# A change to a kernel

A Trainium2 kernel in raw Bass. Each change is traced through the code before it is run; then its result is given, and at the end why.

## The inputs

From the reference program:

~~~python
kernel_name = 'mk_decoder_postln_d2_seqx_r8_3d9e60'
~~~

The reference program's inputs, by name, type and shape:

~~~text
x: float32 [4, 256, 256]
ctx_2048: float32 [4, 256, 256]
L0_attn_Wq: float32 [256, 2048]
L0_attn_Wk: float32 [256, 2048]
L0_attn_Wv: float32 [256, 2048]
L0_attn_Wo: float32 [2048, 256]
L0_xattn_decay: float32 [1, 16, 1]
L0_ffn_norm_w: float32 [256]
L0_ffn_gate_w: float32 [32, 256]
L0_ffn_w13: float32 [32, 256, 256]
L0_ffn_w2: float32 [32, 128, 256]
L0_ffn_shared_gate_w: float32 [256, 128]
L0_ffn_shared_up_w: float32 [256, 128]
L0_ffn_shared_down_w: float32 [128, 256]
L1_attn_w_q: float32 [256, 2048]
L1_attn_w_kv: float32 [256, 1024]
L1_attn_w_dense: float32 [2048, 256]
L1_xattn_Wi: float32 [768, 16]
L1_xattn_bi: float32 [16]
L1_xattn_Wf: float32 [768, 16]
L1_xattn_bf: float32 [16]
L1_xattn_ln_scale: float32 [256]
L1_ffn_gate_weight: float32 [64, 256]
L1_ffn_inv_mapping: int32 [8, 8]
L1_ffn_mask_up_W: float32 [8, 256, 8]
L1_ffn_gate_W: float32 [8, 176, 256]
L1_ffn_gate_qa: float32 [8, 8, 8, 256]
L1_ffn_gate_qb: float32 [8, 8, 176, 8]
L1_ffn_gate_scale: float32 [8, 176]
L1_ffn_up_W: float32 [8, 176, 256]
L1_ffn_up_qa: float32 [8, 8, 8, 256]
L1_ffn_up_qb: float32 [8, 8, 176, 8]
L1_ffn_up_scale: float32 [8, 176]
L1_ffn_down_W: float32 [8, 256, 176]
L1_ffn_down_qa: float32 [8, 8, 8, 176]
L1_ffn_down_qb: float32 [8, 8, 256, 8]
L1_ffn_down_scale: float32 [8, 256]
L1_ffn_sh_gate_W: float32 [352, 256]
L1_ffn_sh_up_W: float32 [352, 256]
L1_ffn_sh_down_W: float32 [256, 352]
~~~

## The kernel

This version passes the check below. Parts that the changes do not touch are left out, as marked.

~~~python
from contextlib import ExitStack
import concourse.bass as bass
from concourse import mybir
import numpy as np
P = 128
B, S, D = 4, 256, 256
T = B * S
NT = T // P
DC = D // P
QT = S // P
HALF = T // 2
H, HD = 16, 128
# ... lines 13 to 22 left out
AX = mybir.AxisListType.X
# ... lines 24 to 29 left out
class Memory:
# ... lines 31 to 37 left out
    def sem(self, name):
        if not self.sems:
            self.stack.callback(self.clear)
        self.sems.append(self.nc.alloc_semaphore(name=name))
# ... lines 42 to 46 left out
def product(pe, out, left, right, start=True, stop=True):
    pe.matmul(out, left[0], right[1], start=start, stop=False)
    pe.matmul(out, left[0], right[0], start=False, stop=False)
    return pe.matmul(out, left[1], right[0], start=False, stop=stop)
# ... lines 51 to 55 left out
class NormState:
# ... lines 57 to 75 left out
    def squares(self, act, tile):
        act.wait_ge(self.centred, tile + 1)
        at_least(act, self.squared, tile - 1)
        act.activation(self.sq[:, tile % 2, :], self.t[:, tile, :], ACT.Square, bias=self.nmean[:, tile:tile + 1],
                       accum_out=self.ssq[:, tile:tile + 1]).then_inc(self.squared, 1)
# ... lines 81 to 87 left out
    def apply(self, dve, tile):
        dve.wait_ge(self.rstd_done, tile + 1)
        dve.tensor_scalar(self.k.x[:, tile, :], self.t[:, tile, :], self.nmean[:, tile:tile + 1],
                          self.rstd[:, tile:tile + 1], ALU.add, ALU.mult).then_inc(self.normed, 1)
class WideNormState(NormState):
    LEAST, UNIT, MOST = 1e-15, 2.0 ** -64, 1e9
    def __init__(self, m, k, tag):
# ... lines 95 to 105 left out
        self.step = m.sem(f"{tag}_step")
        self.steps = 0
    def mean(self, dve, tile, eps=LN_EPS):
        one = slice(tile, tile + 1)
        super().mean(dve, tile)
        dve.wait_ge(self.centred, tile + 1)
        dve.tensor_scalar(self.t[:, tile, :], self.t[:, tile, :], self.nmean[:, one], None, ALU.add
                          ).then_inc(self.shifted, 1)
        dve.wait_ge(self.shifted, tile + 1)
        dve.tensor_reduce(self.amax[:, one], self.t[:, tile, :], AX, ALU.max, apply_absolute_value=True
                          ).then_inc(self.peaked, 1)
        dve.wait_ge(self.peaked, tile + 1)
        dve.tensor_scalar(self.scaled[:, one], self.amax[:, one], self.LEAST, None, ALU.max).then_inc(self.peaked_, 1)
        dve.tensor_scalar(self.reach[:, one], self.amax[:, one], self.UNIT, self.MOST, ALU.mult, ALU.min
                          ).then_inc(self.reached, 1)
        dve.wait_ge(self.peaked_, tile + 1)
        dve.reciprocal(self.inv[:, one], self.scaled[:, one]).then_inc(self.inverted, 1)
        dve.wait_ge(self.reached, tile + 1)
        dve.tensor_tensor(self.reach2[:, one], self.reach[:, one], self.reach[:, one], ALU.mult)
        dve.wait_ge(self.inverted, tile + 1)
        dve.tensor_scalar(self.eps_part[:, one], self.inv[:, one], self.inv[:, one], eps, ALU.mult, ALU.mult
                          ).then_inc(self.prepared, 1)
    def squares(self, act, tile):
        act.wait_ge(self.inverted, tile + 1)
        at_least(act, self.squared, tile - 1)
        act.activation(self.sq[:, tile % 2, :], self.t[:, tile, :], ACT.Square, scale=self.inv[:, tile:tile + 1],
                       accum_out=self.ssq[:, tile:tile + 1]).then_inc(self.squared, 1)
    def power(self, pool, tile):
        one = slice(tile, tile + 1)
        def chain(ins):
            self.steps += 1
            ins.then_inc(self.step, 1)
            pool.wait_ge(self.step, self.steps)
        pool.wait_ge(self.prepared, tile + 1)
        pool.wait_ge(self.squared, tile + 1)
        chain(pool.tensor_scalar(self.var[:, one], self.ssq[:, one], 1.0 / D, self.eps_part[:, one], ALU.mult, ALU.add))
        chain(pool.tensor_tensor(self.rstd[:, one], self.var[:, one], self.k.minus_half[:, 0:1], ALU.pow))
        chain(pool.tensor_scalar(self.ok[:, one], self.reach2[:, one], self.ssq[:, one], 1.0, ALU.mult, ALU.is_lt))
        chain(pool.tensor_tensor(self.factor[:, one], self.rstd[:, one], self.ok[:, one], ALU.mult))
        pool.tensor_tensor(self.scaled[:, one], self.factor[:, one], self.inv[:, one], ALU.mult
                           ).then_inc(self.rstd_done, 1)
    def apply(self, dve, tile):
        dve.wait_ge(self.rstd_done, tile + 1)
        dve.tensor_scalar(self.k.x[:, tile, :], self.t[:, tile, :], self.scaled[:, tile:tile + 1], None, ALU.mult
                          ).then_inc(self.normed, 1)
class Attend:
    PROBS = 4
    TURN, MIX, KEEP = 2, 3, 4
    def __init__(self, m, k, tag, spare):
# ... lines 155 to 163 left out
        self.mix_ps = m.ps(f"{tag}_mix_ps", [P, 2, 512])
# ... lines 165 to 172 left out
        self.mixed_kept = m.sem(f"{tag}_mixed_kept")
    def scores(self, pe, n, b, q, key):
        r, k = b % 2, self.k
        at_least(pe, self.exped, n - 1)
        diagonals = self.score_ps[:, r, :].rearrange("p (a s) -> p a s", a=2)[:, :, 0:P]
        pe.matmul(diagonals, k.ident_bf[:, :], k.mask_bf[:, :].rearrange("p (a s) -> p a s", a=2), start=True,
                  stop=False, skip_group_check=True)
        pe.matmul(self.score_ps[:, r, 0:P], q(0, P), key(0, P), start=False, stop=True, skip_group_check=True)
        pe.matmul(self.score_ps[:, r, P:P + S], q(P, S), key(0, S), start=False, stop=True, skip_group_check=True
                  ).then_inc(self.scored, 1)
# ... lines 183 to 190 left out
    def mix(self, pe, n, b, v):
        r = b % 2
        pe.wait_ge(self.turned_kept, n + 1)
        at_least(pe, self.mixed_kept, n - 1)
        pe.matmul(self.mix_ps[:, r, 0:S], v(0), self.probsT[:, r, 0:S], start=True, stop=False, skip_group_check=True)
        pe.matmul(self.mix_ps[:, r, P:S], v(1), self.probsT[:, r, S:CAUSAL], start=False, stop=True,
# ... lines 197 to 215 left out
        dve.wait_ge(self.inverted, n + 1)
        dve.tensor_scalar(self.probs[:, b, 0:P], self.probs[:, b, 0:P], self.rtotal[:, b, 0:1], None, ALU.mult)
        dve.tensor_scalar(self.probs[:, b, P:P + S], self.probs[:, b, P:P + S], self.rtotal[:, b, 1:2], None,
                          ALU.mult).then_inc(self.normed, 1)
    def keep_turned(self, act, n, b):
        act.wait_ge(self.turned, n + 1)
        at_least(act, self.mixed, n - 1)
        act.activation(self.probsT[:, b % 2, :], self.turn_ps[:, b % 2, 0:CAUSAL], ACT.Copy).then_inc(self.turned_kept, 1)
    def mixed_out(self, b, head):
        return self.k.ctxT[:, bass.ds(head, 1), b * S:(b + 1) * S].rearrange("p a s -> p (a s)")
# ... lines 226 to 234 stand in the diff
        ROT = 4
        w = m.sb("a0_w", [P, 2, 3, DC, HD])
        w_p = Parts(m, "a0_w", [P, 2, 2, DC, HD])
        x_h, x_l = m.sb("a0_x_h", [P, DC, T], F32R), m.sb("a0_x_l", [P, DC, T], F32R)
        qk = m.sb("a0_qk", [P, 2, 2, T])
        v = m.sb("a0_v", [P, 2, NT, HD])
        by_cos = k.h[:, :, :].rearrange("p t d -> p (t d)").rearrange("p (r s) -> p r s", r=ROT)
        swapped = k.hT[:, :, :].rearrange("p c t -> p (c t)").rearrange("p (r s) -> p r s", r=ROT)
        by_sin = m.sb("a0_by_sin", [P, 2, HALF])
        proj_ps = m.ps("a0_proj_ps", [P, 2, 512])
        at = Attend(m, k, "a0", k.y)
        squared = m.sem("a0_squared")
        x_high, x_low = m.sem("a0_x_high"), m.sem("a0_x_low")
        w_high, w_low = m.sem("a0_w_high"), m.sem("a0_w_low")
# ... lines 249 to 268 left out
        with nc.Block() as block:
            @block.sync
            def _(sp):
                def load(h, par):
                    at_least(sp, v_proj, 2 * (h - 2) + 2)
                    for n, name in enumerate(("L0_attn_Wq", "L0_attn_Wk", "L0_attn_Wv")):
                        sp.dma_start(w[:, par, n], I[name][:, bass.ds(h * HD, HD)].rearrange("(c p) d -> p c d", p=P)
# ... lines 276 to 283 left out
            def _(pe):
                def project(h, pair, par, c):
# ... lines 286 to 288 left out
                    else:
                        pe.wait_ge(w_low, 2 * h + PIECE[what] + 1)
                    if isinstance(h, int) and h == 0:
                        pe.wait_ge(x_low, DC * (half + 1))
# ... lines 293 to 297 left out
                    if what == "v":
                        for t in range(NT // 2):
                            for kc in range(DC):
                                last = pe.matmul(proj_ps[:, c % 2, t * HD:(t + 1) * HD],
                                                 k.xT[:, kc, half * HALF + t * P:half * HALF + (t + 1) * P],
                                                 w[:, par, 2, kc, :], start=kc == 0, stop=kc == DC - 1)
                        last.then_inc(v_proj, 1)
                    else:
                        tokens = slice(half * HALF, (half + 1) * HALF)
                        for kc in range(DC):
                            last = product(pe, proj_ps[:, c % 2, :], w_p[:, par, PIECE[what], kc, :],
# ... lines 309 to 317 left out
                def emit(h, pair, par, first, last, ahead):
                    for b in range(B):
                        if b % 2 == 0:
                            pe.wait_ge(rotated, 4 * h + b + 2)
                        at.scores(pe, 4 * h + b, b, lambda i, j: qk[:, par, 0, b * S + i:b * S + j],
# ... lines 323 to 326 left out
                        if b >= at.TURN or not first:
# ... lines 328 to 330 left out
                        elif not first:
# ... lines 332 to 339 left out
            def _(dve):
# ... lines 341 to 352 left out
                for half in range(2):
                    tokens = slice(half * HALF, (half + 1) * HALF)
                    for kc in range(DC):
                        dve.wait_ge(x_high, DC * half + kc + 1)
                        dve.tensor_tensor(x_l[:, kc, tokens], k.xT[:, kc, tokens], x_h[:, kc, tokens], ALU.subtract
                                          ).then_inc(x_low, 1)
# ... lines 359 to 369 left out
                def emit(h, pair, par, first, last, ahead):
                    for b in range(B):
# ... lines 372 to 377 left out
                        if b or not first:
# ... lines 379 to 382 left out
            def _(pool):
# ... lines 384 to 395 left out
                def cut_low(h, par):
                    for piece in range(2):
                        pool.wait_ge(w_high, 2 * h + piece + 1)
                        pool.tensor_tensor(w_p.l[:, par, piece], w[:, par, piece], w_p.h[:, par, piece], ALU.subtract
                                           ).then_inc(w_low, 1)
                cut_low(0, 0)
# ... lines 402 to 404 left out
                cut_low(1, 1)
                def emit(h, pair, par, first, last, ahead):
                    if ahead:
                        cut_low(h + 2, par)
# ... lines 409 to 413 left out
            def _(act):
                def keep_v(h, par, c):
                    half = CHUNKS[c][1]
                    act.wait_ge(v_proj, 2 * h + NV[c])
                    act.activation(v[:, par, half * (NT // 2):(half + 1) * (NT // 2), :].rearrange("p t d -> p (t d)"),
                                   proj_ps[:, c % 2, :], ACT.Copy).then_inc(v_kept, 1)
                def cut_high(h, pair, par):
                    act.wait_ge(w_in[par], 48 * (pair + 1))
                    at_least(act, v_proj, 2 * (h - 1))
                    for piece in range(2):
                        act.activation(w_p.h[:, par, piece], w[:, par, piece], ACT.Copy).then_inc(w_high, 1)
                act.wait_ge(k.x_loaded, k.x_loads)
                for half in range(2):
                    tokens = slice(half * HALF, (half + 1) * HALF)
                    for kc in range(DC):
                        act.activation(x_h[:, kc, tokens], k.xT[:, kc, tokens], ACT.Copy).then_inc(x_high, 1)
# ... lines 430 to 464 left out
def layer0_tail(nc, k, I):
    PAIRS = NT // 2
    with ExitStack() as stack:
# ... lines 468 to 496 left out
        step = m.sem("r_step")
# ... lines 498 to 510 left out
        with nc.Block() as block:
# ... lines 512 to 585 left out
            def _(dve):
                n = [0]
                def chain(ins):
                    n[0] += 1
                    ins.then_inc(step, 1)
                    dve.wait_ge(step, n[0])
# ... lines 592 to 678 left out
            def _(act):
                for t2 in range(PAIRS):
                    act.wait_ge(r_turned, t2 + 1)
                    act.activation(r1[:, 2 * t2:2 * t2 + 2, :].rearrange("p t d -> p (t d)"),
                                   turn_ps[:, t2 % 2, :], ACT.Copy).then_inc(r_kept, 1)
# ... lines 684 to 744 left out
def layer0_experts(nc, k, I):
    RING = 4
    with ExitStack() as stack:
# ... lines 748 to 762 left out
        w_high, w_low = m.sem("e_w_high"), m.sem("e_w_low")
# ... lines 764 to 771 left out
        with nc.Block() as block:
            @block.sync
            def _(sp):
                def load(e, r):
# ... lines 776 to 778 left out
                    at_least(sp, w_low, e - RING + 1)
# ... lines 780 to 789 left out
                def emit(rnd, first, last):
                    for r in range(RING):
# ... lines 792 to 796 left out
                        if not first or r >= 2:
# ... lines 798 to 812 left out
            def _(pool):
                def cut_low(e, r):
                    pool.wait_ge(w_high, e + 1)
                    pool.tensor_tensor(w13_p.l[:, r], w13[:, r], w13_p.h[:, r], ALU.subtract).then_inc(w_low, 1)
                with pool.Fori(0, E0 // RING) as rnd:
                    for r in range(RING):
                        cut_low(RING * rnd + r, r)
            def rounds(eng, emit, peeled=1, beside=None):
                for rnd in range(peeled):
                    emit(rnd, rnd == 0, False)
                if beside:
                    beside(eng, k, I)
# ... lines 825 to 828 left out
            def _(pe):
# ... lines 830 to 837 left out
                def up(e, r, rnd):
                    pe.wait_ge(w_low, e + 1)
                    pe.wait_ge(rowsT_low, e + 1)
                    at_least(pe, act_done, e - 1)
                    for j in range(2):
                        for c in range(DC):
                            last = product(pe, up_ps[:, r % 2, j * CAP:(j + 1) * CAP],
# ... lines 845 to 856 left out
                def emit(rnd, first, last):
                    for r in range(RING):
# ... lines 859 to 862 left out
                        if not (first and r == 0):
# ... lines 864 to 867 left out
            def _(act):
                def keep_rows(e, r):
                    act.wait_ge(turned, e + 1)
                    at_least(act, up_done, e - 1)
                    act.activation(rowsT.h[:, r % 2, :], turn_ps[:, r % 2, :], ACT.Copy).then_inc(rowsT_high, 1)
                def cut_high(e, r, rnd):
                    act.wait_ge(w_in[r], 16 * (rnd + 1))
                    at_least(act, up_done, e - RING + 1)
                    act.activation(w13_p.h[:, r], w13[:, r], ACT.Copy).then_inc(w_high, 1)
                cut_high(0, 0, 0)
                keep_rows(0, 0)
                cut_high(1, 1, 0)
                def emit(rnd, first, last):
                    for r in range(RING):
# ... lines 882 to 884 left out
                        if not (last and r >= RING - 2):
                            cut_high(e + 2, (r + 2) % RING, rnd + (r >= RING - 2))
# ... lines 887 to 889 left out
                rounds(act, emit, beside=layer1_prefetch)
            @block.vector
            def _(dve):
# ... lines 893 to 897 left out
                def rows_low(e, r):
                    dve.wait_ge(rowsT_high, e + 1)
                    dve.tensor_tensor(rowsT.l[:, r % 2, :], turn_ps[:, r % 2, :], rowsT.h[:, r % 2, :], ALU.subtract
                                      ).then_inc(rowsT_low, 1)
                rows_low(0, 0)
                def emit(rnd, first, last):
                    for r in range(RING):
# ... lines 905 to 911 left out
                        if not (first and r == 0):
# ... lines 913 to 915 left out
def norm_tail(block, k, ln, turn_ps, turned, extra_pe=None, pe_after=None, act_after=None, act_first=None):
# ... lines 917 to 919 left out
    def _(act):
        if act_first:
            act_first(act)
        for t in range(NT + LAG + 1):
            if t < NT:
                ln.squares(act, t)
            u = t - LAG - 1
            if u >= 0:
                act.wait_ge(turned, u + 1)
                act.activation(k.xT[:, :, u * P:(u + 1) * P],
                               turn_ps[:, u % 2, 0:D].rearrange("p (c s) -> p c s", c=DC), ACT.Copy
                               ).then_inc(k.xT_ready, 1)
# ... lines 932 to 936 left out
    def _(pe):
        if extra_pe:
            extra_pe(pe)
        for t in range(NT):
            pe.wait_ge(ln.normed, t + 1)
            if t >= 2:
                pe.wait_ge(k.xT_ready, base + t - 1)
# ... lines 944 to 946 left out
            if pe_after and t:
                pe.wait_ge(k.xT_ready, base + t)
                pe_after(pe, t - 1)
        if pe_after:
            pe.wait_ge(k.xT_ready, base + NT)
# ... lines 952 to 954 left out
KV = GROUPS * HD
def layer1_prefetch(act, k, I):
    act.dma_start(k.w_kv[:, :, :], I["L1_attn_w_kv"].rearrange("(c p) e -> p c e", p=P)).then_inc(k.kv_in, 16)
def layer1_loads(sp, k, I):
    sp.dma_start(k.wo1[:, :, :], I["L1_attn_w_dense"].rearrange("(h p) d -> p h d", p=P)).then_inc(k.wo1_in, 16)
    for c in range(DC):
        sp.dma_start(k.cT[:, c, :], I["ctxT"][c * P:(c + 1) * P, :]).then_inc(k.ctx1_in, 16)
    for dst, name in k.loads1:
        sp.dma_start(dst, I[name]).then_inc(k.ctx1_in, 16)
def layer1_attention(nc, k, I):
    UNITS = B * H
    STEPS = 2 * H
    with ExitStack() as stack:
        m = Memory(nc, stack)
# ... lines 969 to 975 stand in the diff
        fetched = k.fetched
        part = m.sem("a1_part")
        w_in = [m.sem("a1_w_in0"), m.sem("a1_w_in1")]
        w_high, w_low = m.sem("a1_w_high"), m.sem("a1_w_low")
        x_low = m.sem("a1_x_low")
# ... lines 981 to 1002 stand in the diff
                for step in range(STEPS):
                    at_least(sp, w_low, step - 1)
                    head = step % H
                    sp.dma_start(w[:, step % 2], I["L1_attn_w_q"][:, head * HD:(head + 1) * HD
                                                                  ].rearrange("(c p) d -> p c d", p=P)
                                 ).then_inc(w_in[step % 2], 16)
                    if step == 6:
                        layer1_loads(sp, k, I)
                    if step == 20:
                        sp.wait_ge(job_kept, number["k", 7] + 1)
                        sp.dma_start(k.spread_w, I["spread"]).then_inc(k.spread_in, 16)
                sp.wait_ge(at.turned, UNITS)
# ... lines 1015 to 1017 left out
            def _(pool):
                def gather(t):
                    for j in range(TOP0):
                        pool.indirect_dma_start(got(t, j), None, k.out_slots[:, :],
                                                bass.IndirectOffsetOnAxis(k.from_slot[:, t, j:j + 1], 0)
                                                ).then_inc(fetched[t], 16)
                def cut_low(step):
                    pool.wait_ge(w_high, step + 1)
                    pool.tensor_tensor(w_p.l[:, step % 2], w[:, step % 2], w_p.h[:, step % 2], ALU.subtract
                                       ).then_inc(w_low, 1)
                gather(0)
                gather(1)
                ln.power(pool, 0)
                gather(2)
# ... lines 1032 to 1039 stand in the diff
                gather(5)
                cut_low(3)
                ln.power(pool, 4)
                gather(6)
                cut_low(4)
                cut_low(5)
                gather(7)
                ln.power(pool, 5)
                cut_low(6)
                cut_low(7)
                ln.power(pool, 6)
                cut_low(8)
                cut_low(9)
                ln.power(pool, 7)
                for step in range(10, STEPS):
                    cut_low(step)
            @block.tensor
            def _(pe):
                def job(kind, which):
                    i = number[kind, which]
                    out = job_ps[:, i % 2, :]
                    at_least(pe, job_kept, i - 1)
                    if kind == "x":
                        pe.wait_ge(ln.normed, which + 1)
                        for c in range(DC):
                            last = pe.transpose(out[:, c * P:(c + 1) * P], k.x[:, which, c * P:(c + 1) * P],
                                                k.ident[:, :])
                    elif kind == "v":
                        pe.wait_ge(k.xT_ready, xT_base + which + 1)
                        if which == 0:
                            pe.wait_ge(k.kv_in, 16)
# ... lines 1071 to 1076 stand in the diff
                        for c in range(DC):
                            last = pe.matmul(out, k.w_kv[:, c, g * HD:(g + 1) * HD],
                                             k.xT[:, c, half * HALF:(half + 1) * HALF], start=c == 0, stop=c == DC - 1)
                    else:
                        half = which // H
                        pe.wait_ge(w_low, which + 1)
                        pe.wait_ge(x_low, 4 * half + 4)
                        for c in range(DC):
                            last = product(pe, out, w_p[:, which % 2, c, :], x_p[:, c, half * HALF:(half + 1) * HALF],
                                           c == 0, c == DC - 1)
                    last.then_inc(job_done, 1)
                def mix(u):
                    step, head, b = of(u)
                    g = head // HPG
                    at.mix(pe, u, u % 4, lambda j: v[:, 2 * b + j, g * HD:(g + 1) * HD])
                for one in first:
# ... lines 1093 to 1103 stand in the diff
                    if u >= at.TURN:
                        at.turn(pe, u - at.TURN, (u - at.TURN) % 4)
                    if u >= at.MIX:
                        mix(u - at.MIX)
                at.turn(pe, UNITS - 2, (UNITS - 2) % 4)
                mix(UNITS - 3)
                at.turn(pe, UNITS - 1, (UNITS - 1) % 4)
                mix(UNITS - 2)
                mix(UNITS - 1)
            @block.vector
            def _(dve):
                parts = [0]
                def add(t):
                    dve.wait_ge(fetched[t], TOP0 * 16)
                    for j in range(TOP0 - 1):
                        dve.scalar_tensor_tensor(k.y[:, t, :], got(t, j), k.weight[:, t, j:j + 1], k.y[:, t, :],
                                                 ALU.mult, ALU.add).then_inc(part, 1)
                        parts[0] += 1
                        dve.wait_ge(part, parts[0])
                    dve.scalar_tensor_tensor(ln.t[:, t, :], got(t, TOP0 - 1), k.weight[:, t, TOP0 - 1:TOP0],
# ... lines 1124 to 1148 stand in the diff
                        ln.apply(dve, APPLY[u])
                    if u in LOW:
                        low(LOW[u])
# ... lines 1152 to 1158 stand in the diff
                    i = number[kind, which]
                    from_ = job_ps[:, i % 2, :]
                    act.wait_ge(job_done, i + 1)
                    if kind == "x":
                        cells = slice(which * P, (which + 1) * P)
                        both = from_[:, 0:D].rearrange("p (c s) -> p c s", c=DC)
                        act.activation(k.xT[:, :, cells], both, ACT.Copy).then_inc(k.xT_ready, 1)
# ... lines 1166 to 1199 stand in the diff
                        ln.squares(act, SQUARE[u])
                at.keep_turned(act, UNITS - 2, (UNITS - 2) % 4)
                at.keep_turned(act, UNITS - 1, (UNITS - 1) % 4)
def layer1_project(nc, k, I):
    with ExitStack() as stack:
        m = Memory(nc, stack)
        y_ps = m.ps("p1_y_ps", [P, 2, 512])
        turn_ps = m.ps("p1_turn_ps", [P, 2, 512])
        ln = NormState(m, k, "ln_d")
        projected = m.sem("p1_projected")
        c_high, c_low = m.sem("p1_c_high"), m.sem("p1_c_low")
        turned = m.sem("p1_turned")
        with nc.Block() as block:
# ... lines 1213 to 1220 left out
            def high(act):
                act.wait_ge(k.spread_in, 16)
                act.activation(k.spread[:, :, :, :, :].rearrange("p a b c r -> p (a b c r)"), k.spread_w, ACT.Copy)
                act.wait_ge(k.ctx1_in, k.ctx1_loads)
                for c in range(DC):
                    act.activation(k.c_p.h[:, c, :], k.cT[:, c, :], ACT.Copy).then_inc(c_high, 1)
            @block.vector
            def _(dve):
                for c in range(DC):
                    dve.wait_ge(c_high, c + 1)
                    dve.tensor_tensor(k.c_p.l[:, c, :], k.cT[:, c, :], k.c_p.h[:, c, :], ALU.subtract
                                      ).then_inc(c_low, 1)
                for t in range(NT):
# ... lines 1234 to 1237 left out
                    if t >= LAG:
                        ln.apply(dve, t - LAG)
                for t in range(NT - LAG, NT):
                    ln.apply(dve, t)
# ... lines 1242 to 1246 left out
LH, LW = 16, 16
# ... lines 1248 to 1254 left out
def layer1_gates(nc, k, I):
    with ExitStack() as stack:
# ... lines 1257 to 1264 left out
        x_p = Parts(m, "g_x", [P, DC, T])
# ... lines 1266 to 1268 left out
        x_high, x_low = m.sem("g_x_high"), m.sem("g_x_low")
        stacked, kept_a, kept_v = m.sem("g_stacked"), m.sem("g_kept_a"), m.sem("g_kept_v")
        gates = m.sem("g_gates")
        step = m.sem("g_step")
# ... lines 1273 to 1283 left out
        with nc.Block() as block:
            @block.tensor
            def _(pe):
                pe.wait_ge(k.ctx1_in, k.ctx1_loads)
                pe.wait_ge(k.xT_ready, k.xT_count)
                for ps, w in ((f_ps, k.w_f), (i_ps, k.w_i)):
                    for b in range(B):
                        for c in range(GATE_K):
                            moving = k.xT if c < DC else k.cT
# ... lines 1293 to 1296 left out
                for n in range(4 * STACKS):
# ... lines 1298 to 1300 left out
                    if n == 2 * STACKS:
                        pe.wait_ge(x_low, DC)
                    tokens = slice(half * HALF, (half + 1) * HALF)
                    whole = x_p if of_x else k.c_p
# ... lines 1305 to 1308 left out
                for n, (rows, done) in enumerate(((g, g_done), (least, least_done))):
                    pe.wait_ge(done, 1)
# ... lines 1311 to 1315 left out
            def _(act):
                act.wait_ge(k.spread_in, 16)
                act.wait_ge(k.xT_ready, k.xT_count)
                for c in range(DC):
                    act.activation(x_p.h[:, c, :], k.xT[:, c, :], ACT.Copy).then_inc(x_high, 1)
# ... lines 1321 to 1324 left out
                act.activation(e[:, :], mag[:, :], ACT.Exp, scale=-1.0).then_inc(e_done, 1)
                act.wait_ge(e_done, 1)
                act.activation(ln1[:, :], e[:, :], ACT.Ln, bias=1.0).then_inc(ln_done, 1)
                for n in BY_ACT:
                    act.wait_ge(stacked, n + 1)
                    act.activation(stack_of(k, n), st_ps[:, n % 4, :], ACT.Copy
# ... lines 1331 to 1334 left out
            def _(dve):
                n = [0]
                def chain(ins):
                    n[0] += 1
                    ins.then_inc(step, 1)
                    dve.wait_ge(step, n[0])
                for c in range(DC):
                    dve.wait_ge(x_high, c + 1)
                    dve.tensor_tensor(x_p.l[:, c, :], k.xT[:, c, :], x_p.h[:, c, :], ALU.subtract).then_inc(x_low, 1)
                dve.wait_ge(f_biased, 1)
                dve.wait_ge(ln_done, 1)
                chain(dve.scalar_tensor_tensor(logf[:, :], f[:, :], 0.0, ln1[:, :], ALU.min, ALU.subtract))
# ... lines 1347 to 1349 left out
                dve.scalar_tensor_tensor(g[:, :], i_ps[:, 0:S], k.b_i[:, 0:1], F[:, :], ALU.add, ALU.subtract
# ... lines 1351 to 1356 left out
                with nc.allow_low_precision("the rest goes to the next part"):
                    chain(dve.tensor_copy(parts[:, 0, :], nM[:, :]))
                    chain(dve.tensor_tensor(left[:, :], nM[:, :], parts[:, 0, :], ALU.subtract))
                    chain(dve.tensor_copy(parts[:, 1, :], left[:, :]))
                    chain(dve.tensor_tensor(left2[:, :], left[:, :], parts[:, 1, :], ALU.subtract))
# ... lines 1362 to 1384 left out
def layer1_lstm(nc, k, I):
# ... lines 1386 to 1391 left out
    with ExitStack() as stack:
# ... lines 1393 to 1419 left out
        step = m.sem("l_step")
        var_done = m.sem("l_var_done")
        rstd_done = m.sem("l_rstd_done")
        STEPS = 11
        AT_HEAD = {9: (0, 1, 2, 3), 10: (4,), 11: (5, 6), 12: (7,), 13: (8,), 14: (9,)}
        with nc.Block() as block:
# ... lines 1426 to 1497 left out
            def _(act):
                def keep_hT(G):
                    act.wait_ge(mixed, G + 1)
                    at_least(act, turned, G - 1)
                    act.activation(hT[:, G % 2, :], hT_ps[:, 0:S], ACT.Copy).then_inc(hT_kept, 1)
# ... lines 1503 to 1531 left out
            def _(dve):
# ... lines 1533 to 1542 left out
                def group_norm(b, i):
                    heads = slice(ROWS * b, ROWS * b + LH)
                    after(b, i)
                    if i == 0:
                        dve.wait_ge(raw_kept, GROUPS_B * (b + 1))
                        done = dve.scalar_tensor_tensor(rnorm[:, :, :], raw[:, :, :, LW], -1.0, raw[:, :, :, LW],
                                                        ALU.mult, ALU.max)
                    elif i == 1:
                        done = dve.tensor_tensor(norm[:, :, :], rnorm[:, :, :], k.least[:, :, heads], ALU.max)
                    elif i == 2:
                        done = dve.tensor_scalar(normed[:, :, :], norm[:, :, :], 1e-6, None, ALU.add)
                    elif i == 3:
                        done = dve.reciprocal(rnorm[:, :, :], normed[:, :, :])
                    elif i == 4:
# ... lines 1557 to 1560 left out
                        done = dve.tensor_reduce(by_head(hsum), hv[:, :, :, :], AX, ALU.add)
                    elif i == 5:
                        done = dve.tensor_scalar(nmu[:, :], hsum[:, :], -1.0 / LW, None, ALU.mult)
                    elif i == 6:
                        done = dve.tensor_tensor(hc[:, :, :, :], hv[:, :, :, :], wide(nmu), ALU.add)
                    elif i == 7:
                        done = dve.tensor_tensor(sq[:, :, :, :], hc[:, :, :, :], hc[:, :, :, :], ALU.mult)
                    elif i == 8:
                        done = dve.tensor_reduce(by_head(ssq), sq[:, :, :, :], AX, ALU.add)
# ... lines 1570 to 1572 left out
                    elif i == 10:
                        dve.wait_ge(rstd_done, b + 1)
                        done = dve.tensor_tensor(hs[:, :, :, :], hc[:, :, :, :], wide(rstd), ALU.mult)
                    else:
                        done = dve.tensor_tensor(k.h[:, QT * b:QT * (b + 1), :],
                                                 hs[:, :, :, :].rearrange("p q h w -> p q (h w)"),
                                                 k.head_scale[:, None, :].to_broadcast([P, QT, D]), ALU.mult)
                    done.then_inc(step, 1)
# ... lines 1581 to 1614 left out
        ln = NormState(m, k, "ln_e")
# ... lines 1616 to 1638 left out
def layer1_route(nc, k, I):
    with ExitStack() as stack:
# ... lines 1641 to 1682 left out
        step = m.sem("s_step")
# ... lines 1684 to 1688 left out
        with nc.Block() as block:
# ... lines 1690 to 1696 left out
            def _(pe):
                pe.wait_ge(loaded, N_LOADS)
                pe.wait_ge(k.xT_ready, k.xT_count)
# ... lines 1700 to 1784 left out
            def _(dve):
                n = [0]
                def chain(ins):
                    n[0] += 1
                    ins.then_inc(step, 1)
                    dve.wait_ge(step, n[0])
# ... lines 1791 to 1812 left out
                for j in range(TOP1):
                    to = hit if j == 0 else chosen[:, j % 2]
                    dve.tensor_tensor(to[:, :, :], k.iota1[:, None, :].to_broadcast([P, NT, E1]),
                                      top_f[:, :, j:j + 1].to_broadcast([P, NT, E1]), ALU.is_equal).then_inc(step, 1)
                    n[0] += 1
                    if j:
                        dve.wait_ge(step, n[0])
# ... lines 1820 to 1856 left out
def layer1_experts(nc, k, I):
    with ExitStack() as stack:
# ... lines 1859 to 1888 left out
        w_high = m.sem("m_w_high")
        w_low = m.sem("m_w_low")
# ... lines 1891 to 1907 left out
        STEPS = 4
# ... lines 1909 to 1915 left out
        with nc.Block() as block:
            @block.sync
            def _(sp):
                def load(e, r):
                    at_least(sp, w_low, PIECES * (e - 1))
                    one = bass.ds(e, 1)
                    for dst, name, pattern in ((mu_w[:, r, :], "mu1", "a p f -> p (a f)"),
# ... lines 1923 to 1927 left out
                        sp.dma_start(dst, I[name][one].rearrange(pattern, p=P)).then_inc(w_in[r], 16)
                    sp.dma_start(up_scale[:, r, :], I["up_scale1"][one, :].to_broadcast([P, AT])).then_inc(w_in[r], 16)
# ... lines 1930 to 1937 left out
            def _(pool):
# ... lines 1939 to 1941 left out
                def cut(rnd, r):
# ... lines 1943 to 1948 left out
                    for piece, (part, whole) in enumerate(((mu[:, r, :], mu_w[:, r, :]), (up[:, r], up_w[:, r]),
                                        (lora[:, r, :], lora_s[:, :]), (dqa[:, r], dqa_w[:, r]),
                                        (down[:, r, 0, :], down_w[:, r, 0, :]), (down[:, r, 1, :], down_s[:, :]))):
                        pool.wait_ge(w_high, PIECES * e + piece + 1)
                        pool.tensor_tensor(part[1], whole, part[0], ALU.subtract).then_inc(w_low, 1)
# ... lines 1954 to 1959 left out
            def _(pe):
                def low_inputs(n, i, e):
                    r, half = i // 2, i % 2
                    if half == 0:
                        pe.wait_ge(w_low, PIECES * e + 1)
# ... lines 1965 to 1972 left out
                def factors(n, i, e):
                    if i % 2 == 0:
                        pe.wait_ge(w_low, PIECES * e + 2)
# ... lines 1976 to 1984 left out
                def gate_up_lora(n, i, e):
                    if i % 2 == 0:
                        pe.wait_ge(w_low, PIECES * e + 3)
# ... lines 1988 to 1991 left out
                def down_input(n, i, e):
                    if i % 2 == 0:
                        pe.wait_ge(w_low, PIECES * (e + 1))
# ... lines 1995 to 2027 left out
            def _(act):
                def weights_high(e, r, rnd):
# ... lines 2030 to 2033 left out
                    act.activation(mu.h[:, r, :], mu_w[:, r, :], ACT.Copy).then_inc(w_high, 1)
                    act.activation(up.h[:, r], up_w[:, r], ACT.Copy).then_inc(w_high, 1)
                    act.activation(lora.h[:, r, :], lora_s[:, :], ACT.Copy).then_inc(w_high, 1)
                    act.activation(dqa.h[:, r], dqa_w[:, r], ACT.Copy).then_inc(w_high, 1)
                    act.activation(down.h[:, r, 0, :], down_w[:, r, 0, :], ACT.Copy).then_inc(w_high, 1)
                    act.activation(down.h[:, r, 1, :], down_s[:, :], ACT.Copy).then_inc(w_high, 1)
                def keep_xe(n, i):
                    act.wait_ge(xe_kept, 2 * n + 2)
                    act.activation(xe_p.h[:, :, :], xe[:, :, :], ACT.Copy).then_inc(xe_high, 1)
                    act.wait_ge(wrep_proj, n + 1)
                    act.activation(wrep[:, i % 2, :], a_ps[:, :], ACT.Copy).then_inc(wrep_kept, 1)
                def keep_aw(n):
                    act.wait_ge(aw_done, n + 1)
                    act.activation(aw_p.h[:, :], aw[:, :], ACT.Copy).then_inc(aw_high, 1)
                weights_high(0, 0, 0)
                act.wait_ge(cleared, 1)
                for r in range(2):
                    act.activation(act1_p.h[:, r, :], act1[:, :], ACT.Copy)
                    act.activation(act1_p.l[:, r, :], act1[:, :], ACT.Copy).then_inc(clear_h, 1)
                keep_xe(0, 0)
                keep_aw(0)
                def emit(rnd, first, last):
                    for i in range(STEPS):
# ... lines 2057 to 2061 left out
                        act.activation(up1[0:REST, :], gu_ps[KR:KR + REST, 2, :], ACT.Copy).then_inc(silu_done, 1)
# ... lines 2063 to 2066 left out
                        act.activation(act1_p.h[0:KR, i % 2, :], act1[0:KR, :], ACT.Copy).then_inc(act_high, 1)
# ... lines 2068 to 2070 left out
                        act.activation(act1_p.h[KR:P, i % 2, :], act1[KR:P, :], ACT.Copy).then_inc(awd_high, 1)
# ... lines 2072 to 2075 left out
            def _(dve):
# ... lines 2077 to 2081 left out
                def xe_rest(n):
                    dve.wait_ge(xe_high, n + 1)
                    dve.tensor_tensor(xe_p.l[:, :, :], xe[:, :, :], xe_p.h[:, :, :], ALU.subtract).then_inc(xe_low, 1)
                def weigh(n, i):
# ... lines 2086 to 2088 left out
                    dve.tensor_tensor(aw_p.l[:, :], aw[:, :], aw_p.h[:, :], ALU.subtract).then_inc(aw_low, 1)
                def add(n, i, e, tiles):
                    for q in tiles:
                        t = i % 2 * 4 + q
                        dve.wait_ge(down_done, 4 * n + q + 1)
                        at_least(dve, added, 4 * (n - 2) + q + 1)
                        dve.scalar_tensor_tensor(k.y[:, t, :], down_ps[:, q % 2, 0:D],
                                                 k.scalar[:, t, bass.ds(e, 1)], k.y[:, t, :],
                                                 ALU.mult, ALU.add).then_inc(added, 1)
# ... lines 2098 to 2101 left out
                def emit(rnd, first, last):
                    for i in range(STEPS):
# ... lines 2104 to 2130 left out
                        dve.tensor_tensor(act1_p.l[KR:P, i % 2, :], act1[KR:P, :], act1_p.h[KR:P, i % 2, :],
                                          ALU.subtract).then_inc(awd_low, 1)
# ... lines 2133 to 2137 left out
        ln = NormState(m, k, "ln_f")
# ... lines 2139 to 2226 left out
    after = np.where(np.arange(P)[:, None] > np.arange(P)[None, :], -1e30, 0.0)
# ... lines 2228 to 2263 left out
def load_inputs(nc, k, I):
    k.x_loads = DC * 16
    first = [(k.cos_q, "cos_q"), (k.sin_q, "sin_q"), (k.cos_k, "cos_k"), (k.sin_k, "sin_k"),
             (k.ident_bf, "ident_bf"), (k.mask_bf, "mask_bf"), (k.ident, "ident")]
    k.n_first = 16 * len(first)
    with nc.Block() as block:
        @block.sync
        def _(sp):
            for c in range(DC):
                sp.dma_start(k.xT[:, c, :], I["xT"][c * P:(c + 1) * P, :]).then_inc(k.x_loaded, 16)
# ... lines 2274 to 2293 left out
def build(nc, I, O):
    with ExitStack() as stack:
# ... lines 2296 to 2298 left out
        k.xT = m.sb("xT", [P, DC, T])
# ... lines 2300 to 2320 left out
        k.xT_ready, k.hT_ready = m.sem("xT_ready"), m.sem("hT_ready")
# ... lines 2322 to 2342 left out
        k.w_kv, k.c_tok, k.wo = k.hT, k.h, k.wo1
# ... lines 2344 to 2353 left out
def constants():
# ... lines 2355 to 2358 left out
    scale = np.float32(1.0 / np.sqrt(HD))
# ... lines 2360 to 2386 left out
    arrays, I = {}, {}
# ... lines 2388 to 2390 left out
        I[name] = nc.dram_tensor(f"in_{name}_dram", v.shape, mybir.dt.from_np(v.dtype), kind="ExternalInput").ap()
# ... lines 2392 to 2397 left out
~~~

## The check

Each version is built for the chip and then run in the instruction-level simulator with its race detector on. The run must end, and the outputs must be finite and agree with the reference within bounds. A version can fail by a data race, a semaphore race, a deadlock, NaN or inf, wrong values, a read of memory that it has not written, or a refusal by the build. The simulator fills memory that was never written with NaN and refuses most reads of bytes that still belong to an earlier tile. The race detector takes semaphore waits and drains, with what follows from them, as order. Queue order serves between TensorE's matmuls and transposes, except in the row-tile case below; on another engine it does not order a compute instruction's write after an earlier compute instruction's read, whatever the distance. It also counts as data races, when nothing orders them, two engines on one PSUM bank and 32-partition quadrant, reads included; two matmuls from different row tiles of one tiling mode into one bank and quadrant; and two Pool instructions in which different Q7 cores both read or both write the same 16 partitions, the cores being counted from each operand's start partition. A wait on an engine's compute instruction covers its earlier compute instructions. Most reads of SBUF or PSUM bytes last written under another tensor's name are refused, padding included.

## Change 1, to the kernel above

~~~diff
--- before.py
+++ after.py
@@ -226,9 +226,9 @@
     def keep_mixed_act(self, act, n, b, head):
         act.wait_ge(self.mixed, n + 1)
         act.activation(self.mixed_out(b, head), self.mix_ps[:, b % 2, 0:S], ACT.Copy).then_inc(self.mixed_kept, 1)
-    def keep_mixed(self, dve, n, b, head):
+    def keep_mixed(self, dve, n, r, b, head):
         dve.wait_ge(self.mixed, n + 1)
-        dve.tensor_copy(self.mixed_out(b, head), self.mix_ps[:, b % 2, 0:S]).then_inc(self.mixed_kept, 1)
+        dve.tensor_copy(self.mixed_out(b, head), self.mix_ps[:, r, 0:S]).then_inc(self.mixed_kept, 1)
 def layer0_attention(nc, k, I):
     with ExitStack() as stack:
         m = Memory(nc, stack)
@@ -969,7 +969,7 @@
         kT, v = k.kT1, k.v1
         w = m.sb("a1_w", [P, 2, DC, HD])
         w_p, x_p = Parts(m, "a1_w", [P, 2, DC, HD]), k.c_p
-        q = k.y[:, 0:4, :].rearrange("p t d -> p (t d)").rearrange("p (r s) -> p r s", r=2)
+        q = k.y[:, 0:4, :]
         ln = NormState(m, k, "ln_c", k.x)
         job_ps = m.ps("a1_job_ps", [P, 2, 512])
         at = Attend(m, k, "a1", k.h)
@@ -981,22 +981,33 @@
         job_done, job_kept = m.sem("a1_job_done"), m.sem("a1_job_kept")
         xT_base = k.xT_count
         k.xT_count += NT
-        first = [("x", 0), ("v", 0), ("x", 1), ("v", 1), ("x", 2), ("v", 2), ("x", 3), ("k", 0), ("q", 0), ("v", 3)]
-        later = [("k", 1), ("k", 2), ("k", 3), ("x", 4), ("v", 4), ("x", 5), ("v", 5), ("x", 6), ("v", 6), ("x", 7),
-                 ("v", 7), ("k", 4), ("k", 5), ("k", 6), ("k", 7)]
+        EARLY = 4
+        first = [("x", 0), ("v", 0), ("x", 1), ("v", 1), ("kb", (0, 0)), ("qb", (0, 0)), ("qb", (1, 0))]
+        later = [("x", 4), ("v", 4), ("x", 5), ("v", 5), ("x", 6), ("v", 6), ("x", 7), ("v", 7),
+                 ("k", 4), ("k", 5), ("k", 6), ("k", 7)]
         beside = [[] for _ in range(UNITS)]
-        for u in range(UNITS):
+        beside[0] = [("kb", (1, 0))]
+        beside[1] = [("kb", (2, 0)), ("x", 2), ("v", 2), ("kb", (3, 0)), ("x", 3), ("kb", (0, 1)), ("qb", (0, 1)),
+                     ("qb", (1, 1)), ("v", 3)]
+        beside[3] = [("kb", (1, 1))]
+        beside[5] = [("kb", (2, 1)), ("kb", (3, 1))]
+        for u in range(2, UNITS):
             if u % 2 == 0 and u // 2 + 1 < STEPS:
                 beside[u].append(("q", u // 2 + 1))
-            elif u // 2 < len(later):
-                beside[u].append(later[u // 2])
+            elif u >= 7 and (u - 7) // 2 < len(later):
+                beside[u].append(later[(u - 7) // 2])
         number = {job: i for i, job in enumerate(first + [job for jobs in beside for job in jobs])}
         ADD, SQUARE, APPLY, LOW = ({first_u + 4 * t: 4 + t for t in range(4)} for first_u in (2, 3, 5, 8))
         def got(t, j):
             row = TOP0 * t + j
             return k.ctxT[:, row // 2, HALF + row % 2 * D:HALF + (row % 2 + 1) * D]
         def of(u):
+            if u < EARLY:
+                return u % 2, u % 2, u // 2
             return u // 2, u // 2 % H, u // (2 * H) * 2 + u % 2
+        def q_job(u):
+            step, head, b = of(u)
+            return number["qb", (head, b)] if u < EARLY else number["q", step]
         with nc.Block() as block:
             @block.sync
             def _(sp):
@@ -1032,8 +1043,6 @@
                 ln.power(pool, 1)
                 gather(3)
                 ln.power(pool, 2)
-                cut_low(0)
-                cut_low(1)
                 ln.power(pool, 3)
                 gather(4)
                 cut_low(2)
@@ -1071,6 +1080,19 @@
                         for c in range(DC):
                             last = pe.matmul(out, k.xT[:, c, which * P:(which + 1) * P], k.w_kv[:, c, KV:2 * KV],
                                              start=c == 0, stop=c == DC - 1)
+                    elif kind == "kb":
+                        g, b = which
+                        pe.wait_ge(k.xT_ready, xT_base + 2 * b + 2)
+                        for c in range(DC):
+                            last = pe.matmul(out[:, 0:S], k.w_kv[:, c, g * HD:(g + 1) * HD],
+                                             k.xT[:, c, b * S:(b + 1) * S], start=c == 0, stop=c == DC - 1)
+                    elif kind == "qb":
+                        step, b = which
+                        pe.wait_ge(w_low, step + 1)
+                        pe.wait_ge(x_low, 2 * b + 2)
+                        for c in range(DC):
+                            last = product(pe, out[:, 0:S], w_p[:, step, c, :], x_p[:, c, b * S:(b + 1) * S],
+                                           c == 0, c == DC - 1)
                     elif kind == "k":
                         half, g = divmod(which, GROUPS)
                         pe.wait_ge(k.xT_ready, xT_base + 4 * half + 4)
@@ -1093,11 +1115,9 @@
                     job(*one)
                 for u in range(UNITS):
                     step, head, b = of(u)
-                    if u % 2 == 0:
-                        pe.wait_ge(job_kept, number["q", step] + 1)
-                    if u == 1:
-                        pe.wait_ge(job_kept, number["v", 3] + 1)
-                    at.scores(pe, u, u % 4, lambda i, j: q[:, step % 2, u % 2 * S + i:u % 2 * S + j],
+                    if u < EARLY or u % 2 == 0:
+                        pe.wait_ge(job_kept, q_job(u) + 1)
+                    at.scores(pe, u, u % 4, lambda i, j: q[:, u % 4, i:j],
                               lambda i, j: kT[:, head // HPG, b * S + i:b * S + j])
                     for one in beside[u]:
                         job(*one)
@@ -1124,25 +1144,36 @@
                                              k.y[:, t, :], ALU.mult, ALU.add, accum_out=ln.sum[:, t:t + 1]
                                              ).then_inc(ln.summed, 1)
                     ln.mean(dve, t)
+                def cut_low(step):
+                    dve.wait_ge(w_high, step + 1)
+                    dve.tensor_tensor(w_p.l[:, step], w[:, step], w_p.h[:, step], ALU.subtract).then_inc(w_low, 1)
                 def low(t):
                     cells = slice(t * P, (t + 1) * P)
                     dve.wait_ge(job_kept, number["x", t] + 1)
                     dve.tensor_tensor(x_p.l[:, :, cells], k.xT[:, :, cells], x_p.h[:, :, cells], ALU.subtract
                                       ).then_inc(x_low, 1)
+                cut_low(0)
+                cut_low(1)
                 add(0)
                 ln.apply(dve, 0)
-                for t in range(1, 4):
-                    add(t)
-                    low(t - 1)
-                    ln.apply(dve, t)
-                low(3)
+                add(1)
+                low(0)
+                ln.apply(dve, 1)
+                low(1)
+                add(2)
+                ln.apply(dve, 2)
+                add(3)
                 for u in range(UNITS):
                     at.maxima(dve, u, u % 4)
                     if u:
                         at.divide(dve, u - 1, (u - 1) % 4)
+                    if u == 1:
+                        ln.apply(dve, 3)
+                        low(2)
+                        low(3)
                     if u >= at.KEEP:
                         step, head, b = of(u - at.KEEP)
-                        at.keep_mixed(dve, u - at.KEEP, b, head)
+                        at.keep_mixed(dve, u - at.KEEP, u % 2, b, head)
                     if u in ADD:
                         add(ADD[u])
                     if u in APPLY:
@@ -1152,7 +1183,7 @@
                 at.divide(dve, UNITS - 1, (UNITS - 1) % 4)
                 for u in range(UNITS - at.KEEP, UNITS):
                     step, head, b = of(u)
-                    at.keep_mixed(dve, u, b, head)
+                    at.keep_mixed(dve, u, u % 2, b, head)
             @block.scalar
             def _(act):
                 def keep(kind, which):
@@ -1166,34 +1197,48 @@
                         done = act.activation(x_p.h[:, :, cells], both, ACT.Copy)
                     elif kind == "v":
                         done = act.activation(v[:, which, :], from_, ACT.Copy)
+                    elif kind == "kb":
+                        g, b = which
+                        done = act.activation(kT[:, g, b * S:(b + 1) * S], from_[:, 0:S], ACT.Copy)
+                    elif kind == "qb":
+                        step, b = which
+                        done = act.activation(q[:, 2 * b + step, :], from_[:, 0:S], ACT.Copy, scale=HD ** -0.5)
                     elif kind == "k":
                         half, g = divmod(which, GROUPS)
                         done = act.activation(kT[:, g, half * HALF:(half + 1) * HALF], from_, ACT.Copy)
                     else:
-                        done = act.activation(q[:, which % 2, :], from_, ACT.Copy, scale=HD ** -0.5)
+                        r = 2 * (which % 2)
+                        done = act.activation(q[:, r:r + 2, :].rearrange("p t d -> p (t d)"), from_, ACT.Copy,
+                                              scale=HD ** -0.5)
                     done.then_inc(job_kept, 1)
                 def cut_high(step):
                     act.wait_ge(w_in[step % 2], 16 * (step // 2 + 1))
-                    if step >= 2:
+                    if step in (2, 3):
+                        act.wait_ge(job_done, number["qb", (step - 2, 1)] + 1)
+                    elif step >= 4:
                         act.wait_ge(job_done, number["q", step - 2] + 1)
                     act.activation(w_p.h[:, step % 2], w[:, step % 2], ACT.Copy).then_inc(w_high, 1)
+                cut_high(0)
+                cut_high(1)
                 ln.squares(act, 0)
                 keep("x", 0)
-                for t in range(1, 4):
-                    ln.squares(act, t)
-                    keep("v", t - 1)
-                    if t == 3:
-                        cut_high(0)
-                        cut_high(1)
-                    keep("x", t)
+                ln.squares(act, 1)
+                keep("v", 0)
+                keep("x", 1)
+                keep("v", 1)
+                ln.squares(act, 2)
                 for one in first[-3:]:
                     keep(*one)
                 for u in range(UNITS):
+                    if u == 1:
+                        ln.squares(act, 3)
                     at.exps(act, u, u % 4)
-                    if u % 2 == 0 and u // 2 + 2 < STEPS:
+                    if 2 <= u and u % 2 == 0 and u // 2 + 2 < STEPS:
                         cut_high(u // 2 + 2)
                     for one in beside[u]:
                         keep(*one)
+                        if one == ("qb", (1, 1)):
+                            cut_high(2)
                     if u >= at.TURN:
                         at.keep_turned(act, u - at.TURN, (u - at.TURN) % 4)
                     if u in SQUARE:
~~~

### Trace

1. The diff, hunk by hunk.
 - `keep_mixed` gains `r`, which picks the `mix_ps` bank; `b` only places the output in `k.ctxT`.
 - `q` becomes `k.y[:, 0:4, :]`, four slots of 256.
 - The job lists change: per-batch `kb` and `qb` jobs come in, `beside[0]`, `beside[1]`, `beside[3]` and `beside[5]` are set by hand, `later` shrinks to 12, and `of` reorders units 0..3.
 - Pool loses `cut_low(0)` and `cut_low(1)`; DVE gains them, so `w_low` has two incrementing engines.
 - PE gains the `kb` and `qb` bodies, scores read slot `u % 4`, and the wait for `("v", 3)` goes.
 - DVE moves `apply(3)`, `low(2)` and `low(3)` to u = 1.
 - ACT moves squares, keeps and `cut_high`.

2. Job numbers. `first` gives x0=0, v0=1, x1=2, v1=3, kb00=4, qb(0,0)=5, qb(1,0)=6. `beside[0]`: kb10=7. `beside[1]`: kb20=8, x2=9, v2=10, kb30=11, x3=12, kb01=13, qb(0,1)=14, qb(1,1)=15, v3=16. Then q2=17 (u=2), kb11=18 (u=3), q3=19 (u=4), kb21=20 and kb31=21 (u=5), q4=22 (u=6), x4=23 (u=7). Odd units 7..29 take the 12 `later` jobs, so k7 is at u=29. Even u takes q up to step 31 at u=60. `number["k", 7]` still exists for SP. No job is lost: the k halves 0..3 are replaced by all eight `kb` pairs.

3. Do units and slots agree? Units 0..3 are (head 0, b 0), (1, 0), (0, 1), (1, 1), the same four pairs as before. `qb` writes slot `2 * b + step`: 0, 1, 2, 3, equal to `u % 4`. For u=4, q2 has r=0 and fills slots 0:2, read at 0 and 1. For u=6, q3 fills 2:4. At u=63, step 31 gives r=2 and slot 3. They agree.

4. `q` lies over `k.y[:, 0:4]`, which `add(t)` accumulates into and reads. Can ACT overwrite a partial sum? qb(0,0) and qb(1,0) write `y[:, 0]` and `y[:, 1]`; their matmuls wait for `x_low` at `2 * b + 2` = 2, from `low(1)`, issued on DVE after `add(0)` and `add(1)`. A wait on a compute instruction covers earlier compute instructions of that engine. For b=1 the value is 4, from `low(3)` after `add(3)`. Later adds use y[:, 4..7]. The line `pe.wait_ge(x_low, 2 * b + 2)` closes it, and `act.wait_ge(job_done, i + 1)` carries it to ACT.

5. Slot reuse: q2 overwrites slots 0 and 1 after `job_done` 18, and PE issued scores 0 and 1 before that job. q3 is issued after scores(3). Both reads are ordered before the writes.

6. Are kT and v present before use? scores(0) waits for `job_kept` 6, covering kb00; scores(1) waits for 7; scores(2) waits for 15, covering kb01=13; scores(3) waits for 16. u=8 is head 4, group 1, and waits for q4, 23, covering kb10 and kb11. Groups 2 and 3 come at u=16 and 24, well past 20 and 21. mix(0) at u=3 needs v0 and v1, covered by 6. mix(2) at u=5 has b=1 and needs v3=16; scores(4) waited for q2 at 18. The removed wait is not missed.

7. Job banks: job i waits for `job_kept` i-1, and ACT keeps in list order, so bank i % 2 is free. `kb` and `qb` use columns 0:256 and each starts with `start=c == 0`. DVE does not read `job_ps`. No bank conflict appears.

8. `w_low` with two incrementers: can Pool's third come before DVE's two? Pool's `cut_low(2)` waits for `w_high` 3, from `cut_high(2)`, which waits for `job_done` 15; PE waited for `w_low` 2 before qb(1,0). So increments 1 and 2 are met only by DVE. SP's step 2 load waits for 1 and step 3 for 2; DVE `cut_low` read `w` after `w_high`, so the overwrite is ordered behind both readers.

9. Reuse of `w_p`: step 2 waits for qb(0,1), the last reader of slot 0; step 3 waits for qb(1,1), the last of slot 1. Step 4 waits for q2 done. `cut_high` runs 0, 1, then 2 inside u=1, 3 at u=2, 4 at u=4, 31 at u=58: each once. Pool's l part follows `w_high`, hence the same readers.

10. Deadlock at the start. ACT: cut_high 0 and 1, squares 0, keep x0. DVE: cut_low 0 and 1, add(0), apply(0), add(1), then low(0), which needs x0 kept. Keep x0 needs apply(0), which is earlier. squares(1) needs mean(1), before low(0). apply(1) needs power(1), whose squares(1) precedes keep v0. low(1) needs keep x1, which needs apply(1), just before it. squares(2) needs add(2), after low(1). apply(2) needs power(2), after gather(3), which issues once power(1) is past. add(3) follows. No circle.

11. Deadlock at u=1. DVE: maxima(1), divide(0), apply(3). apply(3) needs power(3), which needs squares(3), placed by ACT before exps(1), and mean(3) came before the loop. PE's x3 needs apply(3). low(2) needs `job_kept` 10; low(3) needs 13. ACT reaches those after exps(1), whose maxima is earlier. PE's qb(0,1) needs `x_low` 4, after low(3), and kb01 needs four `xT_ready`. ACT's `cut_high(2)` needs job 14 done and SP's second load, gated only by `w_low` 1. Free.

12. At u=2: q2 on PE needs `w_low` 3. Pool passes power(3) and gather(4), then cut_low(2) with `w_high` 3 already coming. add(4) on DVE needs gather(4). cut_low(3) needs cut_high(3), on ACT at u=2; power(4) needs squares(4) at u=3; apply(4) is at u=5. A middle trip, u=8: q5 needs cut_low(5), fed by cut_high(5) at u=6. It advances.

13. Mixed output: PE writes bank `u % 4 % 2`; DVE at u keeps unit u-4 from bank `u % 2`, the same parity; the tail passes `u % 2` for its own u. With b = u // 2 for early units the old `b % 2` would differ, but `r` replaces it. `mixed_out` for b 0 and 1 covers columns 0:512, while `got` starts at `HALF` = 512, so gathered rows are untouched.

14. Pool's power(2) and power(3) are now adjacent. power(3) waits for squared 4, which follows add(3), issued after apply(2), which waited for `rstd_done` 3. So power(2) is finished by then.

15. New operands: DVE `cut_low` subtracts SBUF operands, starting at partition 0 if the allocations are whole, as `[P, ...]` shapes indicate. ACT reads PSUM and writes SBUF. All are legal. Calls of `keep_mixed` in layer 0 would break on the new argument; those lines are left out. `keep_mixed_act` keeps its signature and has no printed caller in layer 1.

16. Weighing: no fault is found. The riskiest new access is ACT's early write of `q` into `k.y[:, 0:2]` while DVE still adds later tiles; `pe.wait_ge(x_low, 2 * b + 2)` closes it. What remains open is an unseen caller or the unseen Attend bodies. The forecast is a pass.

Verdict before the run: it passes the check (chance of passing: 86 in 100).

### Result

The version passed the check. It also gave the right result on a Trainium2 chip.

## Why change 1 passed

A near version failed with a data race:

~~~text
PsumBankConflict: PSUM bank conflict (core 0): DVE READ(a1_mix_ps) and the earlier PE WRITE(a1_mix_ps) both use PSUM bank 6, partitions 0-31, and nothing orders them: the earlier instruction is PE instruction #2060 and engine DVE is only synchronized with PE instructions through #2051.
Prior Instruction I-4297 :  PE Matmult out=[dt.float32@a1_mix_ps_set+128:[[1024, 128], [1, 128]]] in=[dt.float32@a1_probsT_set+256:[[768, 128], [1, 128]], dt.float32@v1_set+1536:[[4096, 128], [1, 128]]] start_tensor_calc=False stop_tensor_calc=True tile_size=(128, 128) tile_position=(0, 0)  update:S[a1_mixed]++1
[cut]
~~~

From that version to this one:

~~~diff
--- before.py
+++ after.py
@@ -227,7 +227,7 @@
         act.wait_ge(self.mixed, n + 1)
         act.activation(self.mixed_out(b, head), self.mix_ps[:, b % 2, 0:S], ACT.Copy).then_inc(self.mixed_kept, 1)
-    def keep_mixed(self, dve, n, b, head):
+    def keep_mixed(self, dve, n, r, b, head):
         dve.wait_ge(self.mixed, n + 1)
-        dve.tensor_copy(self.mixed_out(b, head), self.mix_ps[:, b % 2, 0:S]).then_inc(self.mixed_kept, 1)
+        dve.tensor_copy(self.mixed_out(b, head), self.mix_ps[:, r, 0:S]).then_inc(self.mixed_kept, 1)
 def layer0_attention(nc, k, I):
     with ExitStack() as stack:
@@ -1174,5 +1174,5 @@
                     if u >= at.KEEP:
                         step, head, b = of(u - at.KEEP)
-                        at.keep_mixed(dve, u - at.KEEP, b, head)
+                        at.keep_mixed(dve, u - at.KEEP, u % 2, b, head)
                     if u in ADD:
                         add(ADD[u])
@@ -1184,5 +1184,5 @@
                 for u in range(UNITS - at.KEEP, UNITS):
                     step, head, b = of(u)
-                    at.keep_mixed(dve, u, b, head)
+                    at.keep_mixed(dve, u, u % 2, b, head)
             @block.scalar
             def _(act):
~~~

The delicate place is the `mix_ps` bank. The new `of(u)` gives units 0, 1, 2, 3 the batches 0, 0, 1, 1, while PE still writes with `at.mix(pe, u, u % 4, ...)`, so banks 0, 1, 0, 1. DVE must read by unit parity, and `at.keep_mixed(dve, u - at.KEEP, u % 2, b, head)` does. Then mix(u) reuses a bank only after `at_least(pe, self.mixed_kept, n - 1)` covers the keep of unit u - 2 in it.

The near version read `self.mix_ps[:, b % 2, 0:S]` with the batch of `of`. For unit 1 that is bank slot 0, after a wait for only `mixed` 2. mix(2) writes slot 0 once `mixed_kept` is 1, so nothing orders the pair. The message's PE write fits mix(2): `a1_mix_ps_set+128` and `a1_probsT_set+256` are r = 0, and `v1_set+1536` is row 3 of width 512, hence `2 * b + 1` with b = 1. The message does not name the unit of the DVE read; unit 1 is likely. In the kernel before the change, b had the parity of u, so `b % 2` was right.

The deciding rule, from the PSUM skill page, the check and the message: two engines on one bank and quadrant need an order. The near read would also take unit 1's result from the wrong slot; not run to values.

The trace in hindsight. The forecast was right. Step 13 decided it: PE's `u % 4 % 2` and DVE's `u % 2` agree, and the old `b % 2` "would differ" for the early units. It did not say that the difference would be a race with mix(2). Step 16 ranked the `q` writes into `k.y` as riskier, while the near version broke at the bank. Step 15 left open the unseen layer 0 callers of `keep_mixed`, and step 16 the unseen Attend bodies; the pass settles both for the simulator, and the run on a Trainium2 chip gave the right result.

To carry over. When a change reorders which batch a unit handles, check that every writer and reader of a rotating PSUM bank takes its slot from the same index, and that the reuse wait covers that slot.
